# A change to a kernel

A Trainium2 kernel in raw Bass. Each change is traced through the code before it is run; then its result is given, and at the end why.

## The inputs

From the reference program:

~~~python
kernel_name = 'mk_vit_tower_cls_d2_tok_img768_r4_66144b'
~~~

The reference program's inputs, by name, type and shape:

~~~text
x: float32 [32, 3, 64, 64]
cls_tok: float32 [1, 1, 192]
L0_tok_W: float32 [192, 768]
L0_tok_b: float32 [192]
L0_attn_w_qkv: float32 [192, 576]
L0_attn_b_qkv: float32 [576]
L0_attn_w_l: float32 [12, 12]
L0_attn_b_l: float32 [12]
L0_attn_w_w: float32 [12, 12]
L0_attn_b_w: float32 [12]
L0_attn_w_proj: float32 [192, 192]
L0_attn_b_proj: float32 [192]
L0_ffn_norm_scale: float32 [192]
L0_ffn_gate_w: float32 [16, 192]
L0_ffn_gate_b: float32 [16]
L0_ffn_mlp1_w: float32 [16, 768, 192]
L0_ffn_mlp1_b: float32 [16, 768]
L0_ffn_mlp2_w: float32 [16, 192, 384]
L0_ffn_mlp2_b: float32 [16, 192]
L1_attn_Wb: float32 [192, 192]
L1_attn_bb: float32 [192]
L1_attn_Wd: float32 [192, 1]
L1_attn_bd: float32 [1]
L1_attn_Wi: float32 [192, 192]
L1_attn_bi: float32 [192]
L1_attn_gamma: float32 [192]
L1_attn_beta: float32 [192]
L1_ffn_router_w: float32 [192, 8]
L1_ffn_wi: float32 [8, 192, 768]
L1_ffn_wo: float32 [8, 768, 192]
~~~

## The kernel

This version passes the check below. Parts that the changes do not touch are left out, as marked.

~~~python
from contextlib import ExitStack
import concourse.bass as bass
from concourse import mybir
F32 = mybir.dt.float32
F32R = mybir.dt.float32r
ALU = mybir.AluOpType
ACT = mybir.ActivationFunctionType
AX_X = mybir.AxisListType.X
IMAGES, PATCHES, DIM = 32, 16, 192
SEQ = PATCHES + 1
TOKENS = IMAGES * SEQ
IMG_TILE = 7
TILE = IMG_TILE * SEQ
NTILES = -(-IMAGES // IMG_TILE)
TILE_IMGS = [min(IMG_TILE, IMAGES - IMG_TILE * i) for i in range(NTILES)]
ROWS = [n * SEQ for n in TILE_IMGS]
HALF = TOKENS // 2
KA, KB = 128, DIM - 128
PIX = 768
PIXC = PIX // 128
HEADS, HDIM = 12, 16
HG = HEADS // 2
HROWS = HG * SEQ
E0, F0, TOPK = 16, 384, 4
E1, F1 = 8, 768
C0, C1 = F0 // 128, F1 // 128
W1C = 768
W2C0, W2C1 = C0 * DIM, C1 * DIM
NBLK = DIM // 3
LIMIT = 7.0
EPS = 1e-5
PI = 3.14159265358979
TWO_PI_HI = 6.28125
TWO_PI_LO = 2 * PI - TWO_PI_HI
MAGIC = 12582912.0
def layout(blocks):
    at, out = 0, {}
    for name, n in blocks:
        out[name] = (at, n)
        at += n
    return out, at
# ... lines 42 to 44 left out
PK2, PK2_COLS = layout([
    ("scale", DIM), ("gate_a", E0), ("gate_b", E0), ("gb", E0), ("b1", E0 * 6),
    ("wall_a", 7 * NBLK), ("wall_b", 7 * NBLK), ("ball", 7), ("gamma", DIM), ("beta", DIM),
    ("sel", NBLK), ("rout_a", E1), ("rout_b", E1)])
RW, RW_COLS = layout([
    ("ones", 128), ("bv", DIM), ("bw", HEADS * SEQ), ("b2", DIM)])
def build(nc, xp, tokw, rows, pk1, pk2, w0, w1, out):
    ctx = ExitStack()
    with ctx:
        def sb(name, shape, dt=F32, stack=ctx):
            return stack.enter_context(nc.sbuf_tensor(name, shape, dt))
        def sem(name):
            return ctx.enter_context(nc.semaphore(name))
# ... lines 58 to 68 left out
        ssq = sb("ssq", [128, NTILES])
        gl = sb("gl", [128, NTILES, E0])
        gmax = sb("gmax", [128, NTILES])
        gsum = sb("gsum", [128, NTILES])
        grec = sb("grec", [128, NTILES])
        gexp = sb("gexp", [128, NTILES, E0])
        top8 = sb("top8", [128, NTILES, 8])
        above = sb("above", [128, NTILES, E0])
        equal = sb("equal", [128, NTILES, E0])
        same = [sb(f"same{k}", [128, NTILES, E0]) for k in range(2)]
        count = sb("count", [128, NTILES])
        comb = sb("comb", [128, NTILES, E0])
        eps_t = sb("eps_t", [128, 1])
        hpi_t = sb("hpi_t", [128, 1])
        eps_col, half_pi_col = eps_t[:, 0:1], hpi_t[:, 0:1]
        comb_t = sb("comb_t", [16, NTILES, 128])
        b1x = sb("b1x", [128, E0 * 6])
        xa_hi = sb("xa_hi", [128, TOKENS], F32R)
        xa_lo = sb("xa_lo", [128, TOKENS], F32R)
# ... lines 88 to 130 left out
        hid_hi = [sb(f"hid_hi{k}", [128, C1, TOKENS], F32R) for k in range(2)]
        hid_lo = [sb(f"hid_lo{k}", [128, C1, TOKENS], F32R) for k in range(2)]
        w2_hi = [sb(f"w2_hi{k}", [128, W2C1], F32R) for k in range(2)]
        w2_lo = [sb(f"w2_lo{k}", [128, W2C1], F32R) for k in range(2)]
        lin = sb("lin", [128, C0, TOKENS])
        glu = sb("glu", [128, C0, TOKENS])
        gact = sb("gact", [128, C0, TOKENS])
        aval = sb("aval", [128, C0, TOKENS])
        ps = ctx.enter_context(nc.psum_tensor("ps", [128, 8, 512], F32))
        def p1(name, r=128):
            a, n = PK1[name]
            return pk1_sb[0:r, a:a + n]
        def p2(name, r=128):
            a, n = PK2[name]
            return pk2_sb[0:r, a:a + n]
        def rw(name, r=1):
            a, n = RW[name]
            return rows_sb[0:r, a:a + n]
        def tile_cols(i):
            return slice(TILE * i, TILE * i + ROWS[i])
# ... lines 151 to 171 left out
        moe = [dict(raw1=[sem(f"m{k}_raw1_{j}") for j in range(2)], raw2=[sem(f"m{k}_raw2_{j}") for j in range(2)],
                    **{n: sem(f"m{k}_{n}") for n in ("w1_hi", "w1_lo", "w2_hi", "w2_lo", "up", "glu", "lin", "clamp",
                                                     "gact", "aval", "hid_hi", "hid_lo", "down", "y")})
               for k in range(2)]
        wall_mm, bvec_ready, dec_ready, inj_ready = (sem(n) for n in ("wall_mm", "bvec_ready", "dec_ready", "inj_ready"))
# ... lines 177 to 181 left out
        DOWN_BANKS = (0, 1, 2, 6, 7)
        LAYERS = [
            dict(E=E0, C=C0, W2=W2C0, dram=w0, s=moe[0]),
            dict(E=E1, C=C1, W2=W2C1, dram=w1, s=moe[1]),
        ]
        def periods(eng, n_experts, period):
            period(0, 0, 0, 0, True, True)
            period(1, 1, 0, 1, True, True)
            with eng.Fori(0, n_experts // 2 - 2) as i:
                period(2 * i + 2, 0, i + 1, 2, True, True)
                period(2 * i + 3, 1, i + 1, 2, True, True)
            period(n_experts - 2, 0, n_experts // 2 - 1, 2, True, False)
            period(n_experts - 1, 1, n_experts // 2 - 1, 2, True, False)
            period(n_experts, 0, n_experts // 2, 2, False, False)
        block = ctx.enter_context(nc.Block())
        @block.sync
        def _(sp):
# ... lines 199 to 204 left out
            def load1(layer, dram, e, k):
                sp.dma_start(raw1[k][:], dram[bass.ds(e, 1), :, 0:2 * W1C].rearrange("a p c -> (a p) c"))\
                  .then_inc(layer["s"]["raw1"][k], 16)
            def load2(layer, dram, e, k):
                n = layer["W2"]
                sp.dma_start(raw2[k][:, 0:n], dram[bass.ds(e, 1), :, 2 * W1C:2 * W1C + n].rearrange("a p c -> (a p) c"))\
                  .then_inc(layer["s"]["raw2"][k], 16)
            for n, layer in enumerate(LAYERS):
                s = layer["s"]
                for k in range(2):
                    if n:
                        sp.wait_ge(LAYERS[0]["s"]["w1_hi"], 2 * (E0 - 1 + k))
                        sp.wait_ge(LAYERS[0]["s"]["w1_lo"], 2 * (E0 - 1 + k))
                    load1(layer, layer["dram"], k, k)
                    if n:
                        sp.wait_ge(LAYERS[0]["s"]["w2_hi"], E0 - 1 + k)
                        sp.wait_ge(LAYERS[0]["s"]["w2_lo"], E0 - 1 + k)
                    load2(layer, layer["dram"], k, k)
                with sp.Fori(0, layer["E"] // 2 - 1) as i:
# ... lines 224 to 230 left out
            for i in range(NTILES):
                sp.wait_ge(moe[1]["y"], NTILES * (E1 - 1) + i + 1)
                sp.dma_start(out[tile_cols(i), :], h[0:ROWS[i], i, :]).then_inc(stored, 16)
            sp.wait_ge(stored, 16 * NTILES)
        @block.scalar
        def _(act):
            act.dma_start(ident[:], pk1[:, 0:128]).then_inc(ident_in, 16)
            act.dma_start(pk1_sb[:], pk1).then_inc(pk1_in, 16)
            act.dma_start(pk2_sb[:], pk2).then_inc(pk2_in, 16)
            act.dma_start(wmix[HROWS:HROWS + 1, 0].rearrange("p g n -> p (g n)"),
                          rows[0:1, RW["bw"][0]:RW["bw"][0] + HEADS * SEQ]).then_inc(bw_in, 16)
            def root(k):
                act.wait_ge(ln[k]["mean"], NTILES)
                act.wait_ge(cleared, 8)
                act.activation(sd[:], mv[:, :, 1], ACT.Sqrt, bias=eps_col).then_inc(ln[k]["sd"], 1)
            def evac_transposed(k, b0, n=KB):
                act.wait_ge(tr[k]["mm"], NTILES)
                act.activation(xt[:, 0, 0:4 * TILE].rearrange("p (t c) -> p t c", t=4),
                               ps[:, b0, :].rearrange("p (t c) -> p t c", t=4)[:, :, 0:TILE], ACT.Copy)\
                   .then_inc(tr[k]["act"], 1)
                act.activation(xt[:, 0, 4 * TILE:TOKENS], ps[:, b0 + 2, 0:ROWS[4]], ACT.Copy).then_inc(tr[k]["act"], 1)
                act.activation(xt[0:n, 1, 4 * TILE:TOKENS], ps[0:n, b0 + 2, 128:128 + ROWS[4]], ACT.Copy)\
                   .then_inc(tr[k]["act"], 1)
            def split_x(k, t):
                act.wait_ge(tr[t]["act"], 3)
                act.wait_ge(tr[t]["dve"], 1)
                act.activation(xa_hi[:], xt[:, 0, :], ACT.Copy).then_inc(xhi[k], 1)
                act.activation(xb_hi[:], xt[:, 1, :], ACT.Copy).then_inc(xhi[k], 1)
                act.activation(xb_hl[0:64, :], xt[0:64, 1, :], ACT.Copy).then_inc(xhi[k], 1)
            def split_w1(layer, e, k, pair, reused):
                s = layer["s"]
                act.wait_ge(s["raw1"][k], 16 * pair + 16)
                if reused:
                    act.wait_ge(s["up"], 6 * e - 6)
                for a in (0, W1C):
                    act.activation(w1_hi[k][:, a:a + W1C], raw1[k][:, a:a + W1C], ACT.Copy).then_inc(s["w1_hi"], 1)
            def split_w2(layer, e, k, pair, reused):
                s = layer["s"]
                act.wait_ge(s["raw2"][k], 16 * pair + 16)
                if reused:
                    act.wait_ge(s["down"], NTILES * e - NTILES)
                act.activation(w2_hi[k][:, 0:layer["W2"]], raw2[k][:, 0:layer["W2"]], ACT.Copy).then_inc(s["w2_hi"], 1)
            root(0)
            evac_transposed(0, 5)
            act.wait_ge(pk1_in, 16)
            for c, K in ((0, KA), (1, KB)):
                act.wait_ge(qk_mm, 2 * c + 2)
                act.activation(k_sb[0:K, c, :].rearrange("p (a b) -> p a b", a=2), ps[0:K, 4 * c + 2:4 * c + 4, 0:HALF],
                               ACT.Identity, bias=p1("bqk")[0:K, 2 + c:3 + c]).then_inc(k_ready, 1)
            act.wait_ge(q_ready, 2)
            for g in range(HG):
                act.activation(qg[0:KB, 1, :, g * SEQ:(g + 1) * SEQ], q_sb[0:KB, 1, :].rearrange("p (b n) -> p b n", n=SEQ),
                               ACT.Copy, scale=p1("wl")[0:KB, HEADS + g:HEADS + g + 1]).then_inc(qg_act, 1)
            for i, r in enumerate(ROWS):
                act.wait_ge(v_mm, i + 1)
                act.activation(v_pad[0:r, i].rearrange("p (q o) (k d) -> p q (o k) d", o=2, k=2)[:, :, 0:4:3, :],
                               ps[0:r, i, 0:DIM].rearrange("p (q o d) -> p q o d", o=2, d=HDIM), ACT.Copy).then_inc(v_ready, 1)
            for n in range(5):
                if n < 4:
                    act.wait_ge(sc_mm, n + 1)
                    act.activation(lg[0:HROWS, n, :], ps[0:HROWS, n, 0:HALF], ACT.Identity,
                                   bias=p1("bl")[0:HROWS, n // 2:n // 2 + 1]).then_inc(lg_ready, 1)
                if n:
                    act.wait_ge(lg_shift, n)
                    act.activation(prob[0:HROWS, n - 1, :], lg[0:HROWS, n - 1, :], ACT.Exp).then_inc(exp_ready, 1)
            split_w1(LAYERS[0], 0, 0, 0, False)
            split_w1(LAYERS[0], 1, 1, 0, False)
            evac_transposed(1, 0)
            root(1)
            act.wait_ge(ssq_ready, 2)
            act.activation(sd[:], ssq[:], ACT.Sqrt, bias=eps_col).then_inc(rms_sd, 1)
            evac_transposed(2, 0, 128)
            split_x(0, 2)
            def exps(k, E):
                act.wait_ge(rt[k]["shift"], 1)
                act.activation(gexp[:, :, 0:E], gexp[:, :, 0:E], ACT.Exp).then_inc(rt[k]["exp"], 1)
            def period0(p, k, pair, age, has_up, has_next):
                layer, s = LAYERS[0], moe[0]
                def linear(j):
                    act.wait_ge(s["up"], 6 * p + 2 * j + 2)
                    if age:
                        act.wait_ge(s["aval"], C0 * p - C0 + j + 1)
                    slot = 2 * ((2 * j + 1) % 3)
                    act.activation(lin[:, j, :].rearrange("p (a b) -> p a b", a=2), ps[:, slot:slot + 2, 0:HALF],
                                   ACT.Identity, bias=b1x[:, bass.ds(6 * p + 3 + j, 1)]).then_inc(s["lin"], 1)
                def gated(j):
                    act.wait_ge(s["glu"], C0 * p + j + 1)
                    if age:
                        act.wait_ge(s["aval"], C0 * p - C0 + j + 1)
                    act.activation(gact[:, j, :], glu[:, j, :], ACT.Gelu_apprx_sigmoid).then_inc(s["gact"], 1)
                def high(j, e, b):
                    act.wait_ge(s["aval"], C0 * e + j + 1)
                    if age > 1 and j == 0:
                        act.wait_ge(s["down"], NTILES * p - NTILES)
                    act.activation(hid_hi[b][:, j, :], aval[:, j, :], ACT.Copy).then_inc(s["hid_hi"], 1)
                if age:
                    high(2, p - 1, 1 - k)
                if has_up:
                    linear(0)
                    gated(0)
                    linear(1)
                    high(0, p, k)
                    gated(1)
                    linear(2)
                    gated(2)
                    high(1, p, k)
                if has_next:
                    split_w1(layer, p + 2, k, pair + 1, True)
                if has_up:
                    split_w2(layer, p, k, pair, age > 1)
                if age == 0:
                    exps(0, E0)
                if age == 1:
                    act.wait_ge(ct_mm, NTILES)
                    act.activation(comb_t[:, 0:4, 0:TILE], ps[0:E0, 7, :].rearrange("p (t c) -> p t c", t=4)[:, :, 0:TILE],
                                   ACT.Copy).then_inc(ct_ready, 1)
                    act.activation(comb_t[:, 4, 0:ROWS[4]], ps[0:E0, 6, 0:ROWS[4]], ACT.Copy).then_inc(ct_ready, 1)
            periods(act, E0, period0)
            root(2)
            evac_transposed(3, 5)
            split_w1(LAYERS[1], 0, 0, 0, False)
            split_w1(LAYERS[1], 1, 1, 0, False)
            halves = "p (b t) -> p b t"
            for c in range(3):
                act.wait_ge(wall_mm, c + 1)
                act.activation(bvec[:, c, :], ps[:, c, 0:HALF], ACT.Identity, bias=p2("ball")[:, c:c + 1])\
                   .then_inc(bvec_ready, 1)
            act.wait_ge(wall_mm, 4)
            act.activation(dec[:], ps[:, 6, 0:HALF], ACT.Sigmoid, bias=p2("ball")[:, 6:7]).then_inc(dec_ready, 1)
            act.wait_ge(nsq_ready, 1)
            act.activation(norm[:], norm[:], ACT.Sqrt).then_inc(norm_ready, 1)
            for c in range(3):
                act.wait_ge(wall_mm, 5 + c)
                act.activation(rmat[:, :, c, 3, :].rearrange("p t b -> p b t"),
                               ps[:, 3 + c, 0:HALF].rearrange(halves, t=SEQ), ACT.Identity,
                               bias=p2("ball")[:, 3 + c:4 + c]).then_inc(inj_ready, 1)
            act.wait_ge(ang_ready, 2)
            act.activation(sin_h[:], half_ang[:], ACT.Sin).then_inc(sin_ready, 1)
            act.activation(cos_h[:], habs[:], ACT.Sin, scale=-1.0, bias=half_pi_col).then_inc(sin_ready, 1)
            act.wait_ge(scan_done, 1)
            act.wait_ge(hx_ready, NTILES + 1)
            for c in range(3):
                act.activation(hz[0:64, c, 0:HALF].rearrange(halves, t=SEQ),
                               hs[0:64, :, c, :].rearrange("p t b -> p b t"), ACT.Copy).then_inc(hz_act, 1)
            for i, r in enumerate(ROWS):
                act.wait_ge(ht_mm, i + 1)
                act.activation(xw[0:r, i, :].rearrange("p (b c) -> p c b", c=3),
                               ps[0:r, i, 0:DIM].rearrange("p (c b) -> p c b", c=3), ACT.Copy).then_inc(ht_ready, 1)
            root(3)
            root(4)
            evac_transposed(4, 5, 128)
            split_x(1, 4)
            exps(1, E1)
            def period1(p, k, pair, age, has_up, has_next):
                layer, s = LAYERS[1], moe[1]
                for j in range(C1 if has_up else 0):
                    act.wait_ge(s["up"], 6 * p + j + 1)
                    if j == 0 and age > 1:
                        act.wait_ge(s["down"], NTILES * p - NTILES)
                    slot = 2 * (j % 3)
                    act.activation(hid_hi[k][:, j, :].rearrange("p (a b) -> p a b", a=2), ps[:, slot:slot + 2, 0:HALF],
                                   ACT.Relu).then_inc(s["hid_hi"], 1)
                if has_next:
                    split_w1(layer, p + 2, k, pair + 1, True)
                if has_up:
                    split_w2(layer, p, k, pair, age > 1)
            periods(act, E1, period1)
        @block.gpsimd
        def _(pool):
            pool.memset(eps_t[:], EPS).then_inc(cleared, 1)
            pool.memset(hpi_t[:], PI / 2).then_inc(cleared, 1)
            pool.memset(h[:], 0.0).then_inc(cleared, 1)
            pool.memset(mv[:], 1.0).then_inc(cleared, 1)
            pool.memset(ssq[:], 1.0).then_inc(cleared, 1)
            pool.memset(gl[:], 0.0).then_inc(cleared, 1)
            pool.memset(v_pad[:], 0.0).then_inc(cleared, 1)
            def low_w1(layer, e, k, pair, reused):
                s = layer["s"]
                if reused:
                    pool.wait_ge(s["up"], 6 * e - 6)
                for n, a in enumerate((0, W1C)):
                    pool.wait_ge(s["w1_hi"], 2 * e + n + 1)
                    pool.tensor_tensor(w1_lo[k][:, a:a + W1C], raw1[k][:, a:a + W1C], w1_hi[k][:, a:a + W1C].bitcast(F32),
                                       ALU.subtract).then_inc(s["w1_lo"], 1)
            def low_w2(layer, e, k, pair, reused):
                s, n = layer["s"], layer["W2"]
                if reused:
                    pool.wait_ge(s["down"], NTILES * e - NTILES)
                pool.wait_ge(s["w2_hi"], e + 1)
                pool.tensor_tensor(w2_lo[k][:, 0:n], raw2[k][:, 0:n], w2_hi[k][:, 0:n].bitcast(F32), ALU.subtract)\
                    .then_inc(s["w2_lo"], 1)
            def make_period(layer):
                def period(p, k, pair, age, has_up, has_next):
                    if has_next:
                        low_w1(layer, p + 2, k, pair + 1, True)
                    if has_up:
                        low_w2(layer, p, k, pair, age > 1)
                return period
            pool.wait_ge(pk1_in, 16)
            pool.wait_ge(ln[0]["xn"], NTILES)
            for i, r in enumerate(ROWS):
                pool.tensor_tensor(h[0:r, i, :], h[0:r, i, :], p1("bp", r), ALU.add).then_inc(hb_ready, 1)
            low_w1(LAYERS[0], 0, 0, 0, False)
            low_w1(LAYERS[0], 1, 1, 0, False)
            pool.wait_ge(ln[1]["xn"], NTILES)
            for i, r in enumerate(ROWS):
                pool.tensor_tensor(h[0:r, i, :], h[0:r, i, :], xn[0:r, i, :], ALU.add).then_inc(hx_ready, 1)
            periods(pool, E0, make_period(LAYERS[0]))
            low_w1(LAYERS[1], 0, 0, 0, False)
            low_w1(LAYERS[1], 1, 1, 0, False)
            pool.wait_ge(tr[3]["mm"], NTILES)
            pool.memset(hz[:], 0.0).then_inc(hx_ready, 1)
            pool.wait_ge(ln[2]["xn"], NTILES)
# ... lines 444 to 449 left out
        def _(dve):
# ... lines 451 to 469 left out
            def evac_transposed(k, b0, n=KB):
                dve.wait_ge(tr[k]["mm"], NTILES)
                dve.tensor_copy(xt[0:n, 1, 0:4 * TILE].rearrange("p (t c) -> p t c", t=4),
                                ps[0:n, b0 + 1, :].rearrange("p (t c) -> p t c", t=4)[:, :, 0:TILE]).then_inc(tr[k]["dve"], 1)
            def split_x(k):
                dve.wait_ge(xhi[k], 1)
                dve.tensor_tensor(xa_lo[:], xt[:, 0, :], xa_hi[:].bitcast(F32), ALU.subtract).then_inc(xlo[k], 1)
                dve.wait_ge(xhi[k], 2)
                dve.tensor_tensor(xb_hl[64:128, :], xt[64:128, 1, :], xb_hi[64:128, :].bitcast(F32), ALU.subtract)\
                   .then_inc(xlo[k], 1)
            def route(k, E, top, on_probs):
                s, n = rt[k], [0]
                def step(ins):
                    n[0] += 1
                    ins.then_inc(s["step"], 1)
                    dve.wait_ge(s["step"], n[0])
                g, x, c = gl[:, :, 0:E], gexp[:, :, 0:E], comb[:, :, 0:E]
                over = [128, NTILES, E]
                def each(v):
                    return v.unsqueeze(2).to_broadcast(over)
                def normalize(v):
                    step(dve.tensor_reduce(gsum[:], v, AX_X, ALU.add))
                    step(dve.reciprocal(grec[:], gsum[:]))
                dve.wait_ge(s["mm"], NTILES)
                bank = ps[:, 6, 0:NTILES * E].rearrange("p (t e) -> p t e", e=E)
                for tiles, m in ((slice(0, 4), TILE), (slice(4, 5), ROWS[4])):
                    if k == 0:
                        step(dve.tensor_tensor(gl[0:m, tiles, 0:E], bank[0:m, tiles, :], p2("gb", m).unsqueeze(1)
                                               .to_broadcast([m, tiles.stop - tiles.start, E]), ALU.add))
                    else:
                        step(dve.tensor_copy(gl[0:m, tiles, 0:E], bank[0:m, tiles, :]))
                step(dve.tensor_reduce(gmax[:], g, AX_X, ALU.max))
                dve.tensor_tensor(x, g, each(gmax[:]), ALU.subtract).then_inc(s["shift"], 1)
                key = g
                if on_probs:
                    dve.wait_ge(s["exp"], 1)
                    normalize(x)
                    step(dve.tensor_tensor(x, x, each(grec[:]), ALU.mult))
                    key = x
                for i in range(NTILES):
                    last = dve.max(top8[:, i, :], key[:, i, :])
                    if i < NTILES - 1:
                        last.then_inc(s["step"], 1)
                        n[0] += 1
                step(last)
                bound = top8[:, :, top - 1:top].to_broadcast(over)
                step(dve.tensor_tensor(above[:, :, 0:E], key, bound, ALU.is_gt))
                step(dve.tensor_reduce(count[:], above[:, :, 0:E], AX_X, ALU.add))
                step(dve.tensor_tensor(same[0][:, :, 0:E], key, bound, ALU.is_equal))
                step(dve.tensor_copy(equal[:, :, 0:E], same[0][:, :, 0:E]))
                src, d = 0, 1
                while d < E:
                    a, b = same[src], same[1 - src]
                    dve.tensor_copy(b[:, :, 0:d], a[:, :, 0:d]).then_inc(s["step"], 1)
                    n[0] += 1
                    step(dve.tensor_tensor(b[:, :, d:E], a[:, :, d:E], a[:, :, 0:E - d], ALU.add))
                    src, d = 1 - src, 2 * d
                place = same[src][:, :, 0:E]
                step(dve.tensor_tensor(place, place, each(count[:]), ALU.add))
                step(dve.scalar_tensor_tensor(place, place, float(top), equal[:, :, 0:E], ALU.is_le, ALU.mult))
                step(dve.tensor_tensor(place, place, above[:, :, 0:E], ALU.add))
                if not on_probs:
                    dve.wait_ge(s["exp"], 1)
                last = dve.tensor_tensor(c, place, x, ALU.mult)
                if not on_probs:
                    step(last)
                    normalize(c)
                    last = dve.tensor_tensor(c, c, each(grec[:]), ALU.mult)
                last.then_inc(s["comb"], 1)
# ... lines 539 to 541 left out
                dve.wait_ge(tok_mm, i + 1)
                dve.tensor_tensor(h[0:r, i, :], ps[0:r, i, 0:DIM], tokw_sb[0:r, PIXC, :], ALU.add).then_inc(h0_ready, 1)
            layer_norm(0, h, lambda i: dve.wait_ge(h0_ready, i + 1))
            evac_transposed(0, 5)
            dve.wait_ge(pk1_in, 16)
            delta = p1("delta", HROWS).unsqueeze(1).to_broadcast([HROWS, 2 * HEADS, SEQ])
            dve.tensor_tensor(wmix[0:HROWS].rearrange("p a g n -> p (a g) n"),
                              p1("ww", HROWS).unsqueeze(2).to_broadcast([HROWS, 2 * HEADS, SEQ]), delta, ALU.mult)\
               .then_inc(wmix_ready, 1)
            for c, K in ((0, KA), (1, KB)):
                dve.wait_ge(qk_mm, 2 * c + 1)
                dve.tensor_scalar(q_sb[0:K, c, :].rearrange("p (a b) -> p a b", a=2), ps[0:K, 4 * c:4 * c + 2, 0:HALF],
                                  p1("bqk")[0:K, c:c + 1], HDIM ** -0.5, ALU.add, ALU.mult).then_inc(q_ready, 1)
            dve.wait_ge(q_ready, 2)
            for c, K, g0 in ((0, KA, 0), (0, KA, HG), (1, KB, HG)):
                for g in range(g0, g0 + HG):
                    dve.tensor_scalar(qg[0:K, c, :, g * SEQ:(g + 1) * SEQ], q_sb[0:K, c, :].rearrange("p (b n) -> p b n", n=SEQ),
                                      p1("wl")[0:K, HEADS * c + g:HEADS * c + g + 1], None, ALU.mult).then_inc(qg_dve, 1)
            for n in range(5):
                by = [HROWS, IMAGES // 2, SEQ]
                if n < 4:
                    x = lg[0:HROWS, n, :].rearrange("p (b m) -> p b m", m=SEQ)
                    dve.wait_ge(lg_ready, n + 1)
                    dve.tensor_reduce(smax[0:HROWS, n, :], x, AX_X, ALU.max).then_inc(smax_ready, 1)
                    dve.wait_ge(smax_ready, n + 1)
                    dve.tensor_tensor(x, x, smax[0:HROWS, n, :].unsqueeze(2).to_broadcast(by), ALU.subtract)\
                       .then_inc(lg_shift, 1)
                if n:
                    y = prob[0:HROWS, n - 1, :].rearrange("p (b m) -> p b m", m=SEQ)
                    dve.wait_ge(exp_ready, n)
                    dve.tensor_reduce(ssum[0:HROWS, n - 1, :], y, AX_X, ALU.add).then_inc(ssum_ready, 1)
                    dve.wait_ge(ssum_ready, n)
                    dve.reciprocal(srec[0:HROWS, n - 1, :], ssum[0:HROWS, n - 1, :]).then_inc(srec_ready, 1)
                    dve.wait_ge(srec_ready, n)
                    dve.tensor_tensor(y, y, srec[0:HROWS, n - 1, :].unsqueeze(2).to_broadcast(by), ALU.mult)\
                       .then_inc(prob_ready, 1)
            for i, r in enumerate(ROWS):
                dve.wait_ge(mix_mm, i + 1)
                if i >= 2:
                    dve.wait_ge(tr[1]["mm"], i - 1)
                ni = TILE_IMGS[i]
                by = [r, HEADS, ni, SEQ]
                dve.tensor_tensor(abd[i % 2][0:r, :, 0:r].rearrange("p g (b n) -> p g b n", n=SEQ),
                                  ps[0:r, 4 + i % 2, 0:HEADS * SEQ].rearrange("p (g n) -> p g n", n=SEQ).unsqueeze(2)
                                  .to_broadcast(by),
                                  p1("mask", r)[:, 0:ni].unsqueeze(1).unsqueeze(3).to_broadcast(by), ALU.mult)\
                   .then_inc(abd_ready, 1)
            evac_transposed(1, 0)
            for i, r in enumerate(ROWS):
                dve.wait_ge(proj_mm, i + 1)
                dve.wait_ge(hb_ready, i + 1)
                dve.tensor_tensor(h[0:r, i, :], ps[0:r, 3 + i, 0:DIM], h[0:r, i, :], ALU.add).then_inc(h1_ready, 1)
            layer_norm(1, h, lambda i: dve.wait_ge(h1_ready, i + 1))
            dve.wait_ge(rms_sd, 1)
            dve.wait_ge(ln[1]["xn"], NTILES)
            dve.reciprocal(rstd[:], sd[:]).then_inc(rms_rs, 1)
            dve.wait_ge(rms_rs, 1)
            dve.wait_ge(pk2_in, 16)
            for i, r in enumerate(ROWS):
                dve.scalar_tensor_tensor(xw[0:r, i, :], xn[0:r, i, :], rstd[0:r, i:i + 1], p2("scale", r), ALU.mult, ALU.mult)\
                   .then_inc(t_ready, 1)
            b1v = b1x[:].rearrange("p (e j) -> p e j", j=6)
            p2b = p2("b1").rearrange("p (e j) -> p e j", j=6)
            dve.tensor_copy(b1v[:, :, 0:C0], p2b[:, :, 0:C0]).then_inc(b1_ready, 1)
            dve.tensor_scalar(b1v[:, :, C0:6], p2b[:, :, C0:6], 1.0, None, ALU.add).then_inc(b1_ready, 1)
            evac_transposed(2, 0, 128)
            split_x(0)
            def add_expert(s, p, k, i, age):
                r = ROWS[i]
                dve.wait_ge(s["down"], NTILES * p - NTILES + i + 1)
                if age > 1 or i:
                    dve.wait_ge(s["y"], NTILES * p - NTILES + i)
                dve.scalar_tensor_tensor(h[0:r, i, :], ps[0:r, DOWN_BANKS[i], 0:DIM], comb[0:r, i, bass.ds(p - 1, 1)],
                                         h[0:r, i, :], ALU.mult, ALU.add).then_inc(s["y"], 1)
            def bias_rows():
                for i, r in enumerate(ROWS):
                    dve.wait_ge(b2_mm, i + 1)
                    dve.wait_ge(hx_ready, i + 1)
                    dve.tensor_tensor(h[0:r, i, :], ps[0:r, 6 + i % 2, 0:DIM], h[0:r, i, :], ALU.add)\
                       .then_inc(base_ready, 1)
                dve.wait_ge(rt[0]["comb"], 1)
                dve.wait_ge(base_ready, NTILES)
            def period0(p, k, pair, age, has_up, has_next):
                s = moe[0]
                def gate(j):
                    dve.wait_ge(s["up"], 6 * p + 2 * j + 1)
                    if age:
                        dve.wait_ge(s["gact"], C0 * p - C0 + j + 1)
                    slot = 2 * ((2 * j) % 3)
                    dve.tensor_scalar(glu[:, j, :].rearrange("p (a b) -> p a b", a=2), ps[:, slot:slot + 2, 0:HALF],
                                      b1x[:, bass.ds(6 * p + j, 1)], LIMIT, ALU.add, ALU.min).then_inc(s["glu"], 1)
                def clamp(j):
                    dve.wait_ge(s["lin"], C0 * p + j + 1)
                    dve.tensor_scalar(lin[:, j, :], lin[:, j, :], 1.0 + LIMIT, 1.0 - LIMIT, ALU.min, ALU.max)\
                       .then_inc(s["clamp"], 1)
                def value(j, e, again):
                    dve.wait_ge(s["clamp"], C0 * e + j + 1)
                    dve.wait_ge(s["gact"], C0 * e + j + 1)
                    if again:
                        dve.wait_ge(s["hid_lo"], C0 * e - C0 + j + 1)
                    dve.tensor_tensor(aval[:, j, :], gact[:, j, :], lin[:, j, :], ALU.mult).then_inc(s["aval"], 1)
                def low(j, e, b):
                    dve.wait_ge(s["hid_hi"], C0 * e + j + 1)
                    if age > 1 and j == 0:
                        dve.wait_ge(s["down"], NTILES * p - NTILES)
                    dve.tensor_tensor(hid_lo[b][:, j, :], aval[:, j, :], hid_hi[b][:, j, :].bitcast(F32), ALU.subtract)\
                       .then_inc(s["hid_lo"], 1)
                def add(i):
                    if age:
                        add_expert(s, p, k, i, age)
                if age:
                    low(1, p - 1, 1 - k)
                    value(2, p - 1, age > 1)
                if has_up:
                    gate(0)
                    clamp(0)
                if age:
                    low(2, p - 1, 1 - k)
                if has_up:
                    gate(1)
                    value(0, p, age > 0)
                    clamp(1)
                    gate(2)
                    low(0, p, k)
                    value(1, p, age > 0)
                if age != 1:
                    add(0)
                if has_up:
                    clamp(2)
                if age == 1:
                    bias_rows()
                    add(0)
                for i in range(1, NTILES):
                    add(i)
                if age == 0:
                    route(0, E0, TOPK, False)
            dve.wait_ge(b1_ready, 2)
            periods(dve, E0, period0)
            layer_norm(2, h, lambda i: dve.wait_ge(moe[0]["y"], NTILES * (E0 - 1) + i + 1))
            evac_transposed(3, 5)
            n = [0]
            def step(ins):
                n[0] += 1
                ins.then_inc(rot_step, 1)
                dve.wait_ge(rot_step, n[0])
            step(dve.memset(hs[:, :, 3, :], 1.0))
            dve.wait_ge(bvec_ready, 3)
            step(dve.tensor_tensor(bsq[:], bvec[:], bvec[:], ALU.mult))
            step(dve.tensor_tensor(norm[:], bsq[:, 0, :], bsq[:, 1, :], ALU.add))
            dve.tensor_tensor(norm[:], norm[:], bsq[:, 2, :], ALU.add).then_inc(nsq_ready, 1)
            dve.wait_ge(norm_ready, 1)
            step(dve.tensor_scalar(norm[:], norm[:], 1e-8, None, ALU.max))
            step(dve.tensor_scalar(turns[:], norm[:], 0.25 / PI, MAGIC, ALU.mult, ALU.add))
            step(dve.tensor_scalar(turns[:], turns[:], MAGIC, None, ALU.subtract))
            step(dve.tensor_scalar(half_ang[:], norm[:], 0.5, None, ALU.mult))
            step(dve.scalar_tensor_tensor(half_ang[:], turns[:], -TWO_PI_HI, half_ang[:], ALU.mult, ALU.add))
            step(dve.scalar_tensor_tensor(half_ang[:], turns[:], -TWO_PI_LO, half_ang[:], ALU.mult, ALU.add))
            dve.tensor_scalar(half_ang[:], half_ang[:], 3.1415925, -3.1415925, ALU.min, ALU.max).then_inc(ang_ready, 1)
            dve.wait_ge(ang_ready, 1)
            dve.scalar_tensor_tensor(habs[:], half_ang[:], -1.0, half_ang[:], ALU.mult, ALU.max).then_inc(ang_ready, 1)
            step(dve.reciprocal(rnorm[:], norm[:]))
            dve.wait_ge(sin_ready, 1)
            step(dve.tensor_tensor(rnorm[:], rnorm[:], sin_h[:], ALU.mult))
            step(dve.tensor_tensor(qv[:, 0, :], bvec[:, 2, :], rnorm[:], ALU.mult))
            step(dve.scalar_tensor_tensor(qv[:, 1, :], bvec[:, 1, :], -1.0, rnorm[:], ALU.mult, ALU.mult))
            step(dve.tensor_tensor(qv[:, 2, :], bvec[:, 0, :], rnorm[:], ALU.mult))
            dve.wait_ge(dec_ready, 1)
            by = [128, 3, HALF]
            d2 = dec[:].unsqueeze(1).to_broadcast(by)
            step(dve.scalar_tensor_tensor(dq[:], qv[:], 2.0, d2, ALU.mult, ALU.mult))
            dve.wait_ge(sin_ready, 2)
            step(dve.tensor_tensor(wq[:], dq[:], cos_h[:].unsqueeze(1).to_broadcast(by), ALU.mult))
            step(dve.tensor_tensor(qq[:], dq[:], qv[:], ALU.mult))
            step(dve.tensor_tensor(qx[:, 0:2, :], dq[:, 0:2, :], qv[:, 1:3, :], ALU.mult))
            step(dve.tensor_tensor(qx[:, 2, :], dq[:, 0, :], qv[:, 2, :], ALU.mult))
            step(dve.tensor_tensor(bsq[:], d2, qq[:], ALU.subtract))
            def entry(o, c):
                return rmat[:, :, o, c, :].rearrange("p t b -> p b t")
            def by_image(ap):
                return ap.rearrange("p (b t) -> p b t", t=SEQ)
            for o, (a, b) in enumerate(((1, 2), (2, 0), (0, 1))):
                step(dve.tensor_tensor(entry(o, o), by_image(bsq[:, a, :]), by_image(qq[:, b, :]), ALU.subtract))
            for o, c, pair, w, op in ((0, 1, 0, 2, ALU.subtract), (0, 2, 2, 1, ALU.add), (1, 0, 0, 2, ALU.add),
                                      (1, 2, 1, 0, ALU.subtract), (2, 0, 2, 1, ALU.subtract), (2, 1, 1, 0, ALU.add)):
                step(dve.tensor_tensor(entry(o, c), by_image(qx[:, pair, :]), by_image(wq[:, w, :]), op))
            dve.wait_ge(inj_ready, 3)
            step(dve.tensor_copy(hs[:, 0, 0:3, :], rmat[:, 0, :, 3, :]))
            m = [0]
            def scan_link(ins):
                m[0] += 1
                ins.then_inc(scan_step, 1)
                dve.wait_ge(scan_step, m[0])
            for t in range(1, SEQ):
                scan_link(dve.tensor_tensor(prod[:], rmat[:, t], hs[:, t - 1].unsqueeze(1)
                                            .to_broadcast([128, 3, 4, IMAGES // 2]), ALU.mult))
                last = dve.tensor_reduce(hs[:, t, 0:3, :], prod[:].rearrange("p o c b -> p o b c"), AX_X, ALU.add)
                if t < SEQ - 1:
                    scan_link(last)
            last.then_inc(scan_done, 1)
            dve.wait_ge(scan_done, 1)
            dve.wait_ge(hx_ready, NTILES + 1)
            for c in range(3):
                dve.tensor_copy(by_image(hz[64:128, c, HALF:TOKENS]), hs[64:128, :, c, :].rearrange("p t b -> p b t"))\
                   .then_inc(hz_dve, 1)
            layer_norm(3, xw, lambda i: dve.wait_ge(ht_ready, i + 1))
            dve.wait_ge(base2_ready, NTILES)
            for i, r in enumerate(ROWS):
                dve.wait_ge(ln[3]["xn"], i + 1)
                dve.tensor_tensor(xw[0:r, i, :], xw[0:r, i, :], p2("gamma", r), ALU.mult).then_inc(t_ready, 1)
            for i, r in enumerate(ROWS):
                dve.wait_ge(t_ready, NTILES + i + 1)
                dve.tensor_tensor(h[0:r, i, :], h[0:r, i, :], xw[0:r, i, :], ALU.add).then_inc(h3_ready, 1)
            layer_norm(4, h, lambda i: dve.wait_ge(h3_ready, i + 1))
            evac_transposed(4, 5, 128)
            split_x(1)
            route(1, E1, 1, True)
            dve.wait_ge(rt[1]["comb"], 1)
            def period1(p, k, pair, age, has_up, has_next):
                s = moe[1]
                for j in range(C1):
                    if has_up:
                        dve.wait_ge(s["hid_hi"], C1 * p + j + 1)
                        if j == 0 and age > 1:
                            dve.wait_ge(s["down"], NTILES * p - NTILES)
                        slot = 2 * (j % 3)
                        dve.scalar_tensor_tensor(hid_lo[k][:, j, :].rearrange("p (a b) -> p a b", a=2),
                                                 ps[:, slot:slot + 2, 0:HALF], 0.0,
                                                 hid_hi[k][:, j, :].bitcast(F32).rearrange("p (a b) -> p a b", a=2),
                                                 ALU.max, ALU.subtract).then_inc(s["hid_lo"], 1)
                if age:
                    for i in range(NTILES):
# ... lines 773 to 775 left out
        def _(pe):
            def transposes(k, src, ready, b0, twice):
                for i, r in enumerate(ROWS):
                    ready(i)
                    b, c = (b0, 128 * i) if i < 4 else (b0 + 2, 0)
                    pe.transpose(ps[:, b, c:c + r], src[0:r, i, 0:128], ident[0:r, 0:r])
                    b, c = (b0 + 1, 128 * i) if i < 4 else (b0 + 2, 128)
                    ins = pe.transpose(ps[0:KB, b, c:c + r], src[0:r, i, 128:DIM], ident[0:r, 0:r])
                    if twice:
                        ins = pe.matmul(ps[KB:128, b, c:c + r], src[0:r, i, 128:DIM], ident[0:r, 0:r], start=True,
                                        stop=True, skip_group_check=True)
                    ins.then_inc(tr[k]["mm"], 1)
            def xt_ready(k):
                pe.wait_ge(tr[k]["act"], 3)
                pe.wait_ge(tr[k]["dve"], 1)
            def group(dst, pairs):
                for n, (a, b) in enumerate(pairs):
                    ins = pe.matmul(dst, a, b, start=(n == 0), stop=(n == len(pairs) - 1), skip_group_check=True)
                return ins
# ... lines 795 to 804 left out
            for n, (c, which) in enumerate(((0, 0), (0, 1), (1, 0), (1, 1))):
                K = (KA, KB)[c]
# ... lines 807 to 837 left out
            def mix(i):
                r = ROWS[i]
                pe.wait_ge(prob_ready, 4)
                if i >= 2:
                    pe.wait_ge(abd_ready, i - 1)
                pairs = []
                for hf, K in ((0, HROWS + 1), (1, HROWS)):
                    both = prob[0:K, 2 * hf:2 * hf + 2, :].rearrange("p a b -> p (a b)")
                    pairs.append((both[:, tile_cols(i)], wmix[0:K, hf].rearrange("p g n -> p (g n)")))
                group(ps[0:r, 4 + i % 2, 0:HEADS * SEQ], pairs).then_inc(mix_mm, 1)
            def attend(i):
                r = ROWS[i]
                pe.wait_ge(abd_ready, i + 1)
                for q in range(HEADS // 2):
                    at = 32 * (q % 4)
                    b, c = (q // 4, 128 * i) if i < 4 else (2, 128 * (q // 4))
                    ins = group(ps[at:at + 32, b, c:c + r],
                                [(v_pad[0:r, i, g, :], abd[i % 2][0:r, g, 0:r]) for g in (2 * q, 2 * q + 1)])
                ins.then_inc(tr[1]["mm"], 1)
# ... lines 857 to 870 left out
            for i, r in enumerate(ROWS):
                group(ps[0:r, 6, i * E0:(i + 1) * E0], [
                    (xt[0:KA, 0, tile_cols(i)], p2("gate_a")),
                    (xt[0:KB, 1, tile_cols(i)], p2("gate_b", KB))]).then_inc(rt[0]["mm"], 1)
            def up(layer, p, k, age):
# ... lines 876 to 879 left out
                for j in range(6):
                    if age > 1 and j < 2:
                        pe.wait_ge(s["y"], NTILES * p - 2 * NTILES + 2 + j)
                    if layer is LAYERS[0]:
                        col = (j // 2 + C0 * (j % 2)) * 128
                        if j in (1, 3, 5) and not (first and j < 3):
                            pe.wait_ge(s["glu"], C0 * p + (0, 1, 2)[j // 2])
                        elif j in (0, 2, 4) and not (first and j < 3):
                            pe.wait_ge(s["lin"], C0 * p + (-1, 0, 1)[j // 2])
                    else:
                        col = j * 128
                        if not (first and j < 3):
                            pe.wait_ge(s["hid_lo"], C1 * p + j - 2)
                    slot = 2 * (j % 3)
                    a, b = slice(col, col + 128), slice(W1C + col, W1C + col + 128)
# ... lines 895 to 900 left out
                    ins.then_inc(s["up"], 1)
            def down(layer, p, k, age, has_up):
                s, C, b = layer["s"], layer["C"], 1 - k
                pe.wait_ge(s["hid_lo"], C * p)
                pe.wait_ge(s["w2_hi"], p)
                pe.wait_ge(s["w2_lo"], p)
                for i, r in enumerate(ROWS):
                    if i in (0, 2) and has_up:
                        if layer is LAYERS[0]:
                            pe.wait_ge(s["glu" if i else "lin"], C0 * p + (C0 if i else 2))
                        else:
                            pe.wait_ge(s["hid_lo"], C1 * p + (5 if i else 4))
                    elif age > 1 and (i > 2 or not has_up):
                        pe.wait_ge(s["y"], NTILES * p - 2 * NTILES + i + 1)
                    pairs = []
                    for c in range(C):
                        w = slice(c * DIM, (c + 1) * DIM)
                        pairs += [(hid_hi[b][:, c, tile_cols(i)], w2_hi[b][:, w]), (hid_hi[b][:, c, tile_cols(i)], w2_lo[b][:, w]),
                                  (hid_lo[b][:, c, tile_cols(i)], w2_hi[b][:, w])]
                    group(ps[0:r, DOWN_BANKS[i], 0:DIM], pairs).then_inc(s["down"], 1)
            def x_split(k):
                pe.wait_ge(xhi[k], 3)
                pe.wait_ge(xlo[k], 2)
            def make_period(layer, after, extra):
                def period(p, k, pair, age, has_up, has_next):
                    if has_up:
                        up(layer, p, k, age)
                    if age == after:
                        extra()
                    if age:
                        down(layer, p, k, age, has_up)
                return period
            def bias_rows():
                pe.wait_ge(rt[0]["comb"], 1)
                for i, r in enumerate(ROWS):
                    b, c = (7, 128 * i) if i < 4 else (6, 0)
                    pe.transpose(ps[0:E0, b, c:c + r], comb[0:r, i, :], ident[0:r, 0:r]).then_inc(ct_mm, 1)
                pe.wait_ge(ct_ready, 2)
                for i, r in enumerate(ROWS):
                    if i >= 2:
                        pe.wait_ge(base_ready, i - 1)
                    pe.matmul(ps[0:r, 6 + i % 2, 0:DIM], comb_t[:, i, 0:r], rw("b2", E0), start=True, stop=True)\
                      .then_inc(b2_mm, 1)
                pe.wait_ge(base_ready, NTILES)
            x_split(0)
            periods(pe, E0, make_period(LAYERS[0], 1, bias_rows))
            transposes(3, xn, lambda i: pe.wait_ge(ln[2]["xn"], i + 1), 5, False)
            xt_ready(3)
# ... lines 949 to 971 left out
            def combined():
                pe.wait_ge(rt[1]["comb"], 1)
            periods(pe, E1, make_period(LAYERS[1], 0, combined))
def lay_out(a):
    import numpy as np
    def ab(w):
        second = np.zeros((128, w.shape[1]), w.dtype)
        second[0:KB] = w[KA:DIM]
        return w[0:KA], second
    def every_row(v):
        return np.broadcast_to(v[None], (128, DIM))
    def pack(where, cols, parts, n=128):
        out = np.zeros((n, cols), np.float32)
        for name, (at, width) in where.items():
            p = parts[name]
            out[0:p.shape[0], at:at + width] = p
        return out
# ... lines 989 to 1016 left out
    def comps(w):
        return w.reshape(-1, NBLK, 3).transpose(0, 2, 1).reshape(-1, DIM)
# ... lines 1019 to 1023 left out
    rout_a, rout_b = ab(a["L1_ffn_router_w"])
    b1 = a["L0_ffn_mlp1_b"].reshape(E0, F0, 2).transpose(0, 2, 1).reshape(E0 * 6, 128).T
    pk2 = pack(PK2, PK2_COLS, {
        "scale": every_row(a["L0_ffn_norm_scale"]), "gamma": every_row(a["L1_attn_gamma"]), "beta": every_row(a["L1_attn_beta"]),
        "gate_a": gate_a, "gate_b": gate_b, "gb": np.broadcast_to(a["L0_ffn_gate_b"], (128, E0)), "b1": b1,
        "wall_a": wall_a, "wall_b": wall_b,
        "ball": np.concatenate([ball, ball]), "sel": np.concatenate([np.eye(NBLK, dtype=np.float32)] * 2),
        "rout_a": rout_a, "rout_b": rout_b})
    def expert_blocks(first, second):
        E, C = first.shape[0], second.shape[1] // 128
        tail = first[:, KA:DIM]
        second = second.reshape(E, C, 128, DIM).transpose(0, 2, 1, 3).reshape(E, 128, C * DIM)
        return np.concatenate([first[:, 0:KA], np.concatenate([tail, tail], axis=1), second], axis=2)
    m1 = a["L0_ffn_mlp1_w"].reshape(E0, F0, 2, DIM).transpose(0, 3, 2, 1).reshape(E0, DIM, 2 * F0)
    w0 = expert_blocks(m1, a["L0_ffn_mlp2_w"].transpose(0, 2, 1))
    w1 = expert_blocks(a["L1_ffn_wi"], a["L1_ffn_wo"])
    return {"xp": xp, "tokw": tokw, "rows": rows, "pk1": pk1, "pk2": pk2, "w0": w0, "w1": w1}
def kernel(**inputs):
# ... lines 1042 to 1046 left out
    for name, v in lay_out({k: np.asarray(v) for k, v in inputs.items()}).items():
        v = np.ascontiguousarray(v)
        arrays[f"in_{name}"] = v
        args.append(nc.dram_tensor(f"in_{name}", v.shape, mybir.dt.from_np(v.dtype), kind="ExternalInput").ap())
    args.append(nc.dram_tensor("out_rows", (TOKENS, DIM), F32, kind="ExternalOutput").ap())
# ... lines 1052 to 1055 left out
~~~

## The check

Each version is built for the chip and then run in the instruction-level simulator with its race detector on. The run must end, and the outputs must be finite and agree with the reference within bounds. A version can fail by a data race, a semaphore race, a deadlock, NaN or inf, wrong values, a read of memory that it has not written, or a refusal by the build. The simulator fills memory that was never written with NaN and refuses most reads of bytes that still belong to an earlier tile.

## Change 1, to the kernel above

~~~diff
--- before.py
+++ after.py
@@ -323,8 +323,6 @@
                     if age > 1 and j == 0:
                         act.wait_ge(s["down"], NTILES * p - NTILES)
                     act.activation(hid_hi[b][:, j, :], aval[:, j, :], ACT.Copy).then_inc(s["hid_hi"], 1)
-                if age:
-                    high(2, p - 1, 1 - k)
                 if has_up:
                     linear(0)
                     gated(0)
@@ -336,15 +334,16 @@
                     high(1, p, k)
                 if has_next:
                     split_w1(layer, p + 2, k, pair + 1, True)
-                if has_up:
-                    split_w2(layer, p, k, pair, age > 1)
-                if age == 0:
-                    exps(0, E0)
                 if age == 1:
                     act.wait_ge(ct_mm, NTILES)
                     act.activation(comb_t[:, 0:4, 0:TILE], ps[0:E0, 7, :].rearrange("p (t c) -> p t c", t=4)[:, :, 0:TILE],
                                    ACT.Copy).then_inc(ct_ready, 1)
                     act.activation(comb_t[:, 4, 0:ROWS[4]], ps[0:E0, 6, 0:ROWS[4]], ACT.Copy).then_inc(ct_ready, 1)
+                if has_up:
+                    split_w2(layer, p, k, pair, age > 1)
+                    high(2, p, k)
+                if age == 0:
+                    exps(0, E0)
             periods(act, E0, period0)
             root(2)
             evac_transposed(3, 5)
@@ -634,11 +633,11 @@
                     dve.wait_ge(s["lin"], C0 * p + j + 1)
                     dve.tensor_scalar(lin[:, j, :], lin[:, j, :], 1.0 + LIMIT, 1.0 - LIMIT, ALU.min, ALU.max)\
                        .then_inc(s["clamp"], 1)
-                def value(j, e, again):
-                    dve.wait_ge(s["clamp"], C0 * e + j + 1)
-                    dve.wait_ge(s["gact"], C0 * e + j + 1)
-                    if again:
-                        dve.wait_ge(s["hid_lo"], C0 * e - C0 + j + 1)
+                def value(j):
+                    dve.wait_ge(s["clamp"], C0 * p + j + 1)
+                    dve.wait_ge(s["gact"], C0 * p + j + 1)
+                    if age:
+                        dve.wait_ge(s["hid_lo"], C0 * p - C0 + j + 1)
                     dve.tensor_tensor(aval[:, j, :], gact[:, j, :], lin[:, j, :], ALU.mult).then_inc(s["aval"], 1)
                 def low(j, e, b):
                     dve.wait_ge(s["hid_hi"], C0 * e + j + 1)
@@ -650,29 +649,29 @@
                     if age:
                         add_expert(s, p, k, i, age)
                 if age:
-                    low(1, p - 1, 1 - k)
-                    value(2, p - 1, age > 1)
+                    low(2, p - 1, 1 - k)
                 if has_up:
                     gate(0)
                     clamp(0)
-                if age:
-                    low(2, p - 1, 1 - k)
-                if has_up:
                     gate(1)
-                    value(0, p, age > 0)
+                    value(0)
                     clamp(1)
                     gate(2)
                     low(0, p, k)
-                    value(1, p, age > 0)
-                if age != 1:
-                    add(0)
+                    value(1)
+                if age == 1:
+                    bias_rows()
+                add(0)
                 if has_up:
                     clamp(2)
-                if age == 1:
-                    bias_rows()
-                    add(0)
-                for i in range(1, NTILES):
-                    add(i)
+                add(1)
+                if has_up:
+                    low(1, p, k)
+                add(2)
+                if has_up:
+                    value(2)
+                add(3)
+                add(4)
                 if age == 0:
                     route(0, E0, TOPK, False)
             dve.wait_ge(b1_ready, 2)
~~~

### Trace

1. The hunks, in order.
- ACT `period0`, top: removes `if age: high(2, p - 1, 1 - k)`, touching `hid_hi[1-k][:, 2]`, `aval[:, 2]`, `aval` and `hid_hi`.
- ACT `period0`, end: moves the `comb_t` evacuation (banks 7 and 6, `ct_mm`, `ct_ready`) ahead of `split_w2`, and adds `high(2, p, k)` after it, before `exps`.
- DVE `value`: loses its expert and `again` arguments; it uses `p` and `age`.
- DVE body: `low(1)` and `value(2)` move from the next period into their own period, between adds. `low(2, p-1)` moves to the front. `bias_rows` and `add(0)` move ahead of `clamp(2)`.

2. Counts per expert.
- `aval` is incremented by value(0), value(1), value(2) of p, giving 3p+1, 3p+2, 3p+3.
- `hid_hi` is incremented by high(0), high(1), high(2), giving the same three numbers. Its waits are `C0 * e + j + 1`, which match.
- `hid_lo` in period p runs low(2,p-1)=3p, low(0,p)=3p+1, low(1,p)=3p+2.
- `clamp`, `lin`, `glu` and `gact` stay in 0,1,2 order. Each semaphore has one incrementing engine here, and each threshold names the intended instruction.

3. First trip, p=0, k=0, age 0. Does anything wait on its own successor?
- ACT runs linear/gated/high(0)/high(1), then split_w1(2), split_w2(0), high(2,0,0), exps.
- DVE runs gate0, clamp0, gate1, value0, clamp1, gate2, low0, value1, empty add(0), clamp2, low(1,0), value(2), then `route`.
- high(1) needs `aval` 2, which value(1) gives before low(1). low(1) needs `hid_hi` 2. value(2) needs `clamp` 3 and `gact` 3, both supplied without high(2). high(2,0) needs `aval` 3, which precedes `route`.
- `exps` then waits for `shift`, issued in `route` before the wait on `exp`. split_w1(2) needs `up` 6, and its raw1 load waits on the initial splits. The trip finishes.

4. Second trip, p=1, k=1, age 1, is the tight one.
- DVE: low(2,0,0) needs `hid_hi` 3, given in ACT period 0; `hid_lo` becomes 3. The trip then runs to value(1), with `aval` 5, and enters `bias_rows`, which waits for `b2_mm`.
- PE: up(1) at j=5 needs `glu` 3+2=5, from gate(1), and at j=4 `lin` 4, from linear(0). Both precede DVE's block. PE then waits `ct_ready` 2.
- ACT before the evacuation: high(1,1,1) needs `aval` 5, available. gated(2) needs `glu` 6, from gate(2), available. split_w1(3) needs `up` 12, available, and raw1[1] at 32.
- Printed parts of the sync loop are missing, but the passing order already placed split_w1(3) ahead of `ct_ready`. Its new predecessors add no requirement, because w2 work for expert 0 happened in period 0.
- So would high(2,1), which needs value(2) after `bias_rows`, close a cycle? No. The evacuation now stands before `high(2, p, k)`, so `ct_ready` is given first. That placement is what keeps the trip alive.

5. After `bias_rows` in that trip, DVE's add(0) needs `down` 1.
- PE's down(1) needs `hid_lo` 3, `w2_hi` 1, `w2_lo` 1 and `lin` 5. linear(1) of ACT is already past, and Pool's low_w2(0) follows w1_hi of expert 2 and w2_hi 1, both from ACT period 0.
- i=2 needs `glu` 6, from gate(2), done. Tiles 3 and 4 need no DVE event after `base_ready` 5, which `bias_rows` gave. add(2) is reached, then value(2), and high(2,1) is freed.

6. Middle trip, p=4, k=0, age 2.
- DVE waits: low(2,3,1) `hid_hi` 12; value(0) `hid_lo` 10; value(1) `hid_lo` 11, low(1,3), done last period; add(0) `down` 16 and `y` 15; clamp(2) `lin` 15; low(1,4,0) `hid_hi` 14; add(2) `down` 18; value(2) `hid_lo` 12.
- PE down: `hid_lo` 12, `lin` 14, `glu` 15. None depends on a DVE instruction after add(0), except tiles 3 and 4, with `y` 14 and 15 from period 3.
- ACT: linear(2) needs `aval` 12, value(2) of expert 3, in DVE period 3. split_w2 needs `down` 15. high(2,4) needs `aval` 15. PE's next up(5) needs `y` 17 at j=0, add(1), and 18 at j=1, add(2), both ahead of value(2). No cycle.

7. Overwriting `aval[:, 2]`: are old readers finished?
- value(2) at p=4 waits `hid_lo` 12, posted by low(2,3), which waited `hid_hi` 12 from high(2,3). Both readers are covered.
- For j=1, `hid_lo` 11 covers low(1,3) and through it high(1,3). For j=0, `hid_lo` 10 does so. At p=0 there is no reader and `age` 0 drops the wait correctly.

8. Reuse of `lin`, `gact` and `glu`. Writers linear(j) and gated(j) wait `aval` 3p-3+j+1, the sole late reader value(j,p-1). gate(j) waits `gact` of the previous expert. The value(2) move only makes these earlier.

9. Overwriting `hid_hi[k][:, 2]` in period p: the last reader is the expert p-2 down, run in PE period p-1, total `down` 5p-5.
- The wait sits in `if age > 1 and j == 0`, in high(0), which ACT meets earlier in the same period. low(1,p,k) is likewise behind the wait of low(0,p,k).
- low(2,p-1,1-k) was preceded by low(0,p-1)'s wait. For p=2 its buffer is k=1, never used before. PE meanwhile reads the other buffer.

10. Same-engine reads after writes. The Trainium skill's VectorE page says a queue's order does not protect these. low(1,p) reads `aval[:, 1]` behind `hid_hi`, whose ACT producer waited on `aval`. low(2) is the same. value(2) waits `clamp`. add(0) after `bias_rows` follows `wait_ge(base_ready, NTILES)`, kept.

11. PSUM. Gate(2) reads banks 2,3; linear(2) banks 4,5; down tile 0 and 1 wait for `lin` 3p+2, the reader of banks 0,1; tile 2 waits for gate(2). The `comb_t` copy reads 7 and 6 after `ct_mm` 5, and PE rewrites them only after `ct_ready` 2. The DVE reads in `bias_rows` follow `b2_mm`. No new same-bank overlap.

12. Last trips. p=15: has_up is true, so high(2,15,1), low(1) and value(2) run; `aval` and `hid_hi` reach 48. p=16: ACT does nothing, DVE runs low(2,15,1) with `hid_hi` 48, giving `hid_lo` 48; PE down waits 48 and `y` 71+i. add(0..4) end at `y` 80. Every chunk is computed exactly once, so layer norm input is unchanged.

13. Operands keep their engines and forms; no new tile appears. Weighing: no cycle, count error or uncovered overwrite was found. The riskiest new access is `high(2, p, k)` in period 1 and its pairing with `bias_rows`; the `comb_t` evacuation ahead of it closes the cycle, and in the periods with `age > 1` high(0)'s `down` wait closes the overwrite. The forecast is that the version passes.

Verdict before the run: it passes the check (chance of passing: 93 in 100).

### Result

The version passed the check.

## Why change 1 passed

A near version deadlocked:

~~~text
DeadlockException: Deadlock detected!
simulate(): machine quiescent with 28 timeline(s) still parked — deadlock:
  Core 0: DVE waits for PE, PE waits for ACT, ACT waits for DVE.
  The program has branches, so an instruction said to be still to come may never run.
  Core 0: DVE is stuck at I-1306 (EventSemaphore, just before kernel.py:619): b2_mm (Sem199) is 0 and must be >= 1. PE I-2814 (Matmult, kernel.py:941) would add 1, but PE is stuck at it; 4 more instructions would add to it.
  Core 0: PE is stuck at I-2814 (Matmult, kernel.py:941): ct_ready (Sem1
~~~

From that version to this one:

~~~diff
--- before.py
+++ after.py
@@ -335,4 +335,9 @@
                 if has_next:
                     split_w1(layer, p + 2, k, pair + 1, True)
+                if age == 1:
+                    act.wait_ge(ct_mm, NTILES)
+                    act.activation(comb_t[:, 0:4, 0:TILE], ps[0:E0, 7, :].rearrange("p (t c) -> p t c", t=4)[:, :, 0:TILE],
+                                   ACT.Copy).then_inc(ct_ready, 1)
+                    act.activation(comb_t[:, 4, 0:ROWS[4]], ps[0:E0, 6, 0:ROWS[4]], ACT.Copy).then_inc(ct_ready, 1)
                 if has_up:
                     split_w2(layer, p, k, pair, age > 1)
@@ -340,9 +345,4 @@
                 if age == 0:
                     exps(0, E0)
-                if age == 1:
-                    act.wait_ge(ct_mm, NTILES)
-                    act.activation(comb_t[:, 0:4, 0:TILE], ps[0:E0, 7, :].rearrange("p (t c) -> p t c", t=4)[:, :, 0:TILE],
-                                   ACT.Copy).then_inc(ct_ready, 1)
-                    act.activation(comb_t[:, 4, 0:ROWS[4]], ps[0:E0, 6, 0:ROWS[4]], ACT.Copy).then_inc(ct_ready, 1)
             periods(act, E0, period0)
             root(2)
~~~

The tight place is the trip at `age == 1`. DVE now runs `value(2)` in the same period, after `bias_rows()` and `add(2)`. ACT's `high(2, p, k)` waits for `aval` 6, which only that `value(2)` supplies.

`bias_rows()` on DVE waits for `b2_mm`. PE's `b2_mm` matmuls come after `pe.wait_ge(ct_ready, 2)`, and ACT supplies `ct_ready` through the two `comb_t` copies. In this version those copies stand before `high(2, p, k)`. ACT's instructions ahead of them need at most `aval` 5, `glu` 6, `up` 12 and the raw load for expert 3, and none of these needs a DVE instruction from `bias_rows()` onward.

In the near version the copies follow `high(2, p, k)`, closing a cycle. The message shows it: DVE parked with `b2_mm` at 0, PE I-2814 held on `ct_ready`, and ACT waiting for DVE. The printed text is cut off before it names the ACT wait. In the code, the only wait ahead of the copies that needs a DVE instruction behind `bias_rows()` is the one on `aval` 6 in `high(2, p, k)`. The rule is in the code: a wait on an in-order queue holds everything issued behind it.

Overwrites stay covered: `value(2)` waits for `hid_lo` of the previous expert, and `high(0)` and `low(0)` wait for `down` before the reused `hid_hi` and `hid_lo` buffers are rewritten. Behaviour on a chip: not run.

The trace in hindsight. The forecast was right. Step 4 decided it: it asked whether `high(2,1)` closes a cycle through `bias_rows` and closed that with the position of the `comb_t` evacuation, the lines whose placement separates the two versions. Step 5 carried the trip through to `value(2)`.

No step's reasoning is false, but step 13 words one point the wrong way round: the `comb_t` evacuation ahead of `high(2, p, k)` does not close the cycle, it keeps the cycle from forming, as step 4 says. The recounts agree: `glu` 5 and `lin` 4 for up(1), `up` 12, `down` 16 and 18 at p=4, `y` 17 and 18 for up(5), `y` 71+i at p=16.

Steps 3 to 5 rested partly on the left-out sync loop for the raw loads; the pass settles that those loads arrive in the simulator.

To carry over. When a step that waits on another engine moves into the same trip as a one-off handshake among three engines, follow the special trip and check that each engine gives its part of the handshake before it waits on work placed behind that handshake.
